# A change to a kernel

A Trainium2 kernel in raw Bass. Each change is traced through the code before it is run; then its result is given, and at the end why.

## The inputs

From the reference program:

~~~python
kernel_name = 'mk_gps_d1_gnn_r8_cc8d86'
~~~

The reference program's inputs, by name, type and shape:

~~~text
x: float32 [1250, 512]
src: int32 [41250]
dst: int32 [41250]
L0_gnn_lin_W: float32 [512, 512]
L0_gnn_lin_b: float32 [512]
L0_gnn_lin_a: float32 [512]
L0_gnn_conv_W1: float32 [2, 512, 512]
L0_gnn_conv_b1: float32 [2, 512]
L0_gnn_conv_a: float32 [2]
L0_gnn_conv_W2: float32 [2, 512, 512]
L0_gnn_conv_b2: float32 [2, 512]
L0_gnn_bn_gamma: float32 [2, 512]
L0_gnn_bn_beta: float32 [2, 512]
L0_mix_w_qkv: float32 [512, 1536]
L0_mix_w_out: float32 [512, 512]
L0_mix_b_out: float32 [512]
L0_mix_ln_scale: float32 [512]
L0_ffn_gfc1_w: float32 [512, 512]
L0_ffn_gfc1_b: float32 [512]
L0_ffn_gfc2_w: float32 [8, 512]
L0_ffn_gfc2_b: float32 [8]
L0_ffn_W1: float32 [256, 512]
L0_ffn_b1: float32 [256]
L0_ffn_W2: float32 [512, 256]
L0_ffn_b2: float32 [512]
L0_ffn_ln_g: float32 [512]
L0_ffn_ln_b: float32 [512]
L0_ffn_tv_W1: float32 [8, 256, 512]
L0_ffn_tv_b1: float32 [8, 256]
L0_ffn_tv_W2: float32 [8, 512, 256]
L0_ffn_tv_b2: float32 [8, 512]
L0_ffn_tv_ln_g: float32 [8, 512]
L0_ffn_tv_ln_b: float32 [8, 512]
~~~

## The kernel

This version passes the check below. Parts that the changes do not touch are left out, as marked.

~~~python
from contextlib import ExitStack
import concourse.bass as bass
from concourse import mybir
F32 = mybir.dt.float32
F16 = mybir.dt.float16
I32 = mybir.dt.int32
ALU = mybir.AluOpType
ACT = mybir.ActivationFunctionType
AX = mybir.AxisListType
N, D, H, F, E, L, EDGES = 1250, 512, 8, 256, 8, 2, 41250
DH = D // H
P = 125
# ... lines 13 to 15 left out
KB = D // 128
FB = F // 128
CH = 2 * P
J = N // CH
# ... lines 20 to 30 left out
OHS = 4 * KB * CH + 5 * D + 96
# ... lines 32 to 36 left out
TURN = {"xn": 0, "mix": HT, "bn": HT + 1, "x2": HT + 1 + 3 * L, "out": 2 * HT + 1 + 3 * L}
BN_PARTS = ((0, 2), (2, 3), (3, 4))
S_X, S_W, S_H, S_K, S_Q, S_M = 16.0, 256.0, 1 / 16, 256.0, 1024.0, 256.0
S_XW = 1 / (S_X * S_W)
COL = {}
for _name, _n in (("lin_b", 4), ("lin_a", 4), ("b1", 8), ("b2", 8), ("gamma", 8), ("beta", 8), ("conv_a", 2),
                  ("gfc1_b", 4), ("ffn_b1", 2), ("tv_b1", 16), ("gfc2_b", 8), ("gfc2_bc", 1)):
    COL[_name] = (sum(n for _, n in COL.values()), _n)
NCOL = sum(n for _, n in COL.values())
# ... lines 46 to 53 stand in the diff
Q_FIRST, KN_LAG = 7, 2
QV = [("q", _t) for _t in range(Q_FIRST)]
for _t in range(T):
    QV += [("v", _t)] + ([("q", Q_FIRST + _t)] if Q_FIRST + _t < T else [])
assert len(QV) == 2 * T and 2 * (Q_FIRST - KN_LAG) == T
USES = {
    "z": [("qv", 2 * T, "dve", 0), ("ctx", 2, "dve", 1), ("m", KB, "dve", 1)],
    "n": [("mix", T, "dve", 0), ("ffn2", T, "dve", 0)],
    "t": [("lin", 20, "act", 0), ("k", 20, "dve", 0), ("agg0", 20, "act", 0), ("down0", 20, "act", 0),
# ... lines 63 to 69 left out
def before(family, phase, who=None, high=False):
    total = 0
    for name, uses, by, hi in USES[family]:
        if name == phase:
            return total
        if (who is None or by == who) and (hi or not high):
            total += uses
# ... lines 77 to 85 left out
def first_window(phase):
    at = 0
    for name, n in WINDOWS.items():
        if name == phase:
            return at
        at += n
    raise KeyError(phase)
assert sum(WINDOWS.values()) == NWIN and J == HT
# ... lines 94 to 96 left out
def gps_block(nc, dram):
    with ExitStack() as ctx:
        def sb(name, shape, dt=F32):
            return ctx.enter_context(nc.sbuf_tensor(name, shape, dt))
        def sem(name):
            return ctx.enter_context(nc.semaphore(name))
        ps = ctx.enter_context(nc.psum_tensor("ps", [128, 8, 512], F32))
        def bank(family, slot):
            if family == "t":
                return ps[:, slot, 0:CH]
            return ps[:, {"z": 0, "n": 0, "x": 4, "y": 6}[family] + slot, :]
        x = sb("x", [P, T, D])
        r1 = sb("r1", [128, T * D])
        r2 = sb("r2", [128, T * D])
        r3 = sb("r3", [128, T * D])
        late = sb("late", [128, 2 * T * D + N * T // 2])
        r4, r5 = late[:, 0:T * D], late[:, T * D:2 * T * D]
        adj = late[0:P, 2 * T * D:].bitcast(F16).rearrange("p (h d) -> p h d", h=T)
# ... lines 115 to 129 left out
        mm = r5[:, 0:KB * D].bitcast(F16).rearrange("p (h k n) -> p h k n", h=2, k=KB)
# ... lines 131 to 133 left out
        hid_t = tr16(r2, FB)
        centred = nat32(r1)
        squares = r4[0:P, 0:2 * D].rearrange("p (b c) -> p b c", b=2)
        tv = late[:, 0:2 * E * KB * F].rearrange("p (w e n) -> p w e n", w=2, e=E)
        stage = sb("stage", [128, KB * D])
        wm32 = stage[:, :].rearrange("p (w n) -> p w n", w=2)
        wslot = sb("wslot", [128, SLOTS, 2, KB, D], F16)
        wm16 = wslot[:, 2].rearrange("p h k n -> p (h k n)").rearrange("p (w h n) -> p w h n", w=2, h=2)
        w1m = wm16[:, 0].rearrange("p h (k f) -> p h k f", k=KB)
        w2m = wm16[:, 1].rearrange("p h (k c) -> p h k c", k=FB)
        assert WEIGHTS.index("gate") % SLOTS == 0
        ohs = sb("ohs", [128, OHS], F16)
        oh_s = ohs[0:P, 0:2 * OH_S].rearrange("p (b c s) -> p b c s", b=2, c=WC)
        oh_d = ohs[0:P, 2 * OH_S:2 * (OH_S + OH_D)].rearrange("p (b c n) -> p b c n", b=2, c=WC)
# ... lines 148 to 155 stand in the diff
        lo_b = ohs[0:P, OHS - (T - LO_TILES) * N:].rearrange("p (h d) -> p h d", h=T - LO_TILES)
        ident = sb("ident", [128, 128])
        cols = sb("cols", [128, NCOL])
        rows = sb("rows", [P, 2, D])
        keys = sb("keys", [P, KEYS])
        sources = sb("sources", [P, KEYS, RUN], F16)
        heads = sb("heads", [P, KEYS])
        iota_mem = sb("iota", [P, 2 * D], F16)
        iota_d = iota_mem[:, 0:SPAN].rearrange("p (d h) -> p d h", h=T)
# ... lines 165 to 197 left out
        g_part, g_terms = stat[:, 64:64 + E], stat[:, 80:80 + E * KB].rearrange("p (e k) -> p e k", e=E)
        gcol = sb("gcol", [128, E])
        grow = heads[0:E, 0:P]
        b1m = sb("b1m", [128, FB])
        gfc2 = sb("gfc2", [128, KB, E])
        prep = late[:, 2 * T * D:]
# ... lines 204 to 210 left out
        lin_neg = prep[:, 3000:3000 + KB * CH].rearrange("p (m n) -> p m n", m=KB)
# ... lines 212 to 216 left out
        got_tvrow, got_wm, got_tv, got_ln = sem("got_tvrow"), sem("got_wm"), sem("got_tv"), sem("got_ln")
# ... lines 218 to 238 left out
        g_ready, g_col, g_vec, diag_ready, b1_done, b2_sum, b2_added, b2_split, b2_ready = sems(
            "g_ready", "g_col", "g_vec", "diag_ready", "b1_done", "b2_sum", "b2_added", "b2_split", "b2_ready")
        merged, pe_merged, wm_high, wm_split = sems("merged", "pe_merged", "wm_high", "wm_split")
# ... lines 242 to 272 left out
        def load_x(queue, pair):
            for lo, hi in ((0, P16), (P16, P)):
                queue.dma_start(x[lo:hi, 2 * pair:2 * pair + 2, :], dram["x"][lo:hi, 2 * pair:2 * pair + 2, :]).then_inc(got_x[pair], 16)
        block = ctx.enter_context(nc.Block())
        @block.sync
        def _(sp):
            load_x(sp, 0)
            sp.dma_start(stage[:, :], dram["w_lin"]).then_inc(got_w, 16)
            load_x(sp, 1)
            load_x(sp, 2)
            sp.dma_start(cols[:, :], dram["cols"]).then_inc(got_cols, 16)
            load_x(sp, 3)
            load_x(sp, 4)
            for lo, hi in ((0, P16), (P16, P)):
                sp.dma_start(ints[lo:hi], dram["edges"][lo:hi]).then_inc(got_edges, 16)
                sp.dma_start(heads_i[lo:hi], dram["heads"][lo:hi]).then_inc(got_edges, 16)
            sp.dma_start(gfc2[:, :, :], dram["gfc2"]).then_inc(got_tvrow, 16)
            for i, name in enumerate(WEIGHTS[1:], 1):
                if i == 1:
                    sp.wait_ge(lin_low, KB)
                else:
                    sp.wait_ge(w_split, i - 1)
                sp.dma_start(stage[:, :], dram["w_" + name]).then_inc(got_w, 16)
                if i == 1:
                    for lo, hi in ((0, P16), (P16, P)):
                        sp.dma_start(rows[lo:hi, 0:2, :], dram["mix_rows"][lo:hi]).then_inc(got_rows, 16)
            sp.wait_ge(mixed, T)
            sp.dma_start(rows[:, :, :], dram["ln_rows"][:, 0:2]).then_inc(got_ln, 16)
            sp.wait_ge(adj_ready, 1)
            sp.dma_start(b2_row, dram["ln_rows"][:, 2]).then_inc(got_ln, 16)
            sp.wait_ge(tmp_free, KB + KB * J * L)
            sp.dma_start(tvrow, dram["tv_rows"]).then_inc(got_tvrow, 16)
# ... lines 305 to 312 stand in the diff
                for lo, hi in ((0, P16), (P16, P)):
                    sp.dma_start(dram["out"][lo:hi, t, :], x2_nat[lo:hi, t, :]).then_inc(stored, 16)
            sp.wait_ge(stored, 32 * T)
        @block.tensor
        def _(pe):
            for f in USES:
                pe.sem_inc(free[f, "act"], RING[f])
                pe.sem_inc(free[f, "dve"], RING[f])
# ... lines 321 to 324 left out
            def window(phase, i):
# ... lines 326 to 328 left out
                _, at = nc.values_load_multi_w_load_instructions(
# ... lines 330 to 332 left out
                nc.tensor.matmul(ps[:, 6 + slot, 0:WK], zeros[:, :], iota_mem[:, 0:WK], start=True, stop=False)
                pe.wait_ge(oh_ready, w + 1)
                for c in range(WC):
                    mm_ = nc.tensor.matmul(ps[:, 6 + slot, bass.ds(at[c], SPAN)], oh_s[:, slot, c, :], oh_d[:, slot, c, :],
# ... lines 337 to 355 left out
            def down(layer):
                w = weight(f"down{layer}")
                with pe.Fori(0, BY_CHUNK) as j:
                    pe.wait_ge(tmp_free, KB + KB * J * layer + KB * j + KB)
                    product_chunk(f"down{layer}", w, a_t, j, bass.ts(j, CH))
                if layer:
                    pe.wait_ge(got_tvrow, 32)
                    for r in range(2):
                        wait_bank(pe, "x", "rows", r, r)
                        nc.tensor.matmul(bank("x", r)[0:P, :], ones[0:E, 0:P], tvrow[:, r, :], start=True, stop=True
                                         ).then_inc(full["x"], 1)
                for i, (m, j) in enumerate(DOWN):
                    if i >= ENDS:
                        pe.wait_ge(tmp_free, KB + KB * J * layer + KB * j + KB)
                        product(f"down{layer}", i, i % KB, w, m, a_t, slice(j * CH, (j + 1) * CH))
# ... lines 371 to 392 left out
            def flip_tile_to_t(family, phase, src, t):
                wait_bank(pe, family, phase, t, t % 2)
                for m in range(KB):
                    mm_ = nc.tensor.transpose(bank(family, t % 2)[:, m * P:(m + 1) * P],
                                              src[:, t, m * 128:(m + 1) * 128], ident[0:P, 0:P])
                mm_.then_inc(full[family], 1)
            def flip_tile_to_nat(family, phase, src, t, ready=None):
                wait_bank(pe, family, phase, t, t % 2)
                for m in range(KB):
                    if ready:
                        ready(m)
                    mm_ = nc.tensor.transpose(bank(family, t % 2)[0:P, m * 128:(m + 1) * 128],
                                              src[:, m, t * P:(t + 1) * P], ident[:, :])
# ... lines 406 to 470 left out
            for t in range(T):
# ... lines 472 to 480 left out
                if t == T - 4:
                    pe.wait_ge(chk_ready, 1)
                    nc.tensor.matmul(ps[0:1, 6, 0:2], ones[0:P, 0:1], chk[:, 0:2], start=True, stop=True).then_inc(chk_sum, 1)
# ... lines 484 to 491 left out
            def gather(layer, general):
# ... lines 493 to 500 left out
                if layer:
                    chunk_sums(0, slice(0, CH), [T - 1])
                with pe.Fori(layer, J) as j:
                    chunk_sums(j, bass.ts(j, CH), range(T))
            def layers(general):
                for layer in range(L):
# ... lines 507 to 509 left out
                    else:
                        wait_weight(pe, "up1")
                        for t in range(T + 2):
                            if t < T:
                                up_tile(1, t)
                            if t >= 2:
                                wait_done(pe, "x", "up1", t - 1)
                                for m in range(KB if t < T + 1 else 0):
                                    if t == 2:
                                        wait_bank(pe, "t", "agg1", m, m)
                                    add_tiles(1, m, [t - 2], lambda h: adj[:, h], slice(0, CH), start=True)
# ... lines 521 to 523 left out
            with pe.If(is_rare):
                with pe.Fori(0, NWIN) as w:
                    pe.wait_ge(g_low, w + 1)
                    nc.tensor.matmul(ps[0:P, 6, 0:WK], general[:, 2, 0:P], general[:, 2, P:], start=True, stop=False)
                    with pe.Fori(0, COLS // 2) as c:
                        pe.wait_ge(g_oh, w * (COLS // 2) + c + 2)
                        for b in range(2):
                            mm_ = nc.tensor.matmul(ps[0:P, 6, 0:WK], general[:, b, 0:P], general[:, b, P:],
                                                   start=False, stop=False)
                        mm_.then_inc(g_used, 1)
                    nc.tensor.matmul(ps[0:P, 6, 0:WK], general[:, 2, 0:P], general[:, 2, P:], start=False, stop=True
# ... lines 535 to 551 left out
            for g in range(HT):
                wait_done(pe, "x", "x2", 2 * g + 2)
                for m in range(KB):
                    product("gate", KB * g + m, m, weight("gate"), m, x2_t, slice(g * CH, (g + 1) * CH))
                    if m == 1 and g + 1 < HT:
                        flip_x2(g + 1)
                if g + 3 < HT:
                    flip_gnn(g + 3)
            pe.wait_ge(g_ready, 1)
            wait_bank(pe, "x", "g", 0, 0)
# ... lines 562 to 590 stand in the diff
            natural("ffn2", hid_t, w2m, blocks=FB, ready=lambda i: pe.wait_ge(tmp_free, KB + 2 * KB * J + J + i + 1),
# ... lines 592 to 598 stand in the diff
            def scale_weight(name):
                i = WEIGHTS.index(name)
                act.wait_ge(got_w, 16 * (i + 1))
                nc.scalar.activation(stage[:, :], stage[:, :], ACT.Copy, scale=S_W).then_inc(w_scaled, 1)
            def high_weight(name, scale=1.0):
                i = WEIGHTS.index(name)
                if scale == 1.0:
                    act.wait_ge(w_scaled, i - 1)
                else:
                    act.wait_ge(got_w, 16 * (i + 1))
                wait_slot(act, i)
                nc.scalar.activation(wslot[:, i % SLOTS, 0].rearrange("p k n -> p (k n)"), stage[:, :], ACT.Copy, scale=scale
# ... lines 611 to 614 left out
            def window(phase, i):
                w = first_window(phase) + i
                act.wait_ge(adj_full, w + 3)
                nc.scalar.activation(adj[:, :, w * WIN:(w + 1) * WIN], ps[0:P, 6 + w % 2, 0:WK].rearrange("p (d h) -> p h d", h=T),
                                     ACT.Copy, accum_out=adj_sum[:, w:w + 1]).then_inc(adj_freed, 1)
            def deviations(lo, hi, turn, rows_=P, scaled=0):
                act.wait_ge(var_ready, turn + 1)
                nc.scalar.activation(std[0:rows_, lo:hi], mv[0:rows_, lo:hi, 1], ACT.Sqrt,
                                     bias=eps[0:rows_, scaled:scaled + 1], scale=S_X ** -2 if scaled == 1 else 1.0
                                     ).then_inc(std_ready, 1)
            def high_tile_nat(family, phase, dst, scale, t, slot):
                wait_full(act, family, phase, t)
                nc.scalar.activation(dst[:, 0, t, :], bank(family, slot)[0:P, :], ACT.Copy, scale=scale
                                     ).then_inc(high[family], 1)
            def normalize(dst, src, t):
                nc.scalar.activation(dst[:, t, :], src[:, t, :], ACT.Identity, bias=shift[0:P, t:t + 1],
                                     scale=rstd[0:P, t:t + 1]).then_inc(ln_done, 1)
            def high_tile_t(phase, dst, t, scale=1.0):
                wait_full(act, "x", phase, t)
                nc.scalar.activation(dst[:, 0, :, t * P:(t + 1) * P],
                                     bank("x", t % 2)[:, 0:KB * P].rearrange("p (k n) -> p k n", k=KB), ACT.Copy,
                                     scale=scale).then_inc(high["x"], 1)
            def high_lin(m):
                act.wait_ge(got_w, 16)
                nc.scalar.activation(quarter(wslot[:, 0, 0].rearrange("p k n -> p (k n)"), m), quarter(stage[:, :], m), ACT.Copy,
                                     scale=S_W).then_inc(lin_high, 1)
            def lin_blocks(j, blocks):
                chunk = slice(j * CH, (j + 1) * CH)
                for m in blocks:
# ... lines 644 to 646 left out
                    nc.scalar.activation(lin_neg[:, m, :], bank("t", m), ACT.Relu, bias=lin_minus[:, m:m + 1], scale=-1 / S_W)
                    nc.scalar.activation(lin_t[:, m, chunk], bank("t", m), ACT.Relu, bias=lin_bias[:, m:m + 1], scale=1 / S_W
                                         ).then_inc(free["t", "act"], 1)
            def high_in(j, blocks):
                chunk = slice(j * CH, (j + 1) * CH)
                for m in blocks:
                    act.wait_ge(lin_out, KB * j + m + 1)
                    nc.scalar.activation(in_t[:, 0, m, chunk], lin_t[:, m, chunk], ACT.Copy).then_inc(in_high, 1)
# ... lines 655 to 699 left out
            for m in range(KB):
                nc.scalar.activation(k_t[:, m, :], k_t[:, m, :], ACT.Exp, bias=kneg[:, m:m + 1],
                                     accum_out=ksum[:, m:m + 1]).then_inc(k_exp, 1)
            for i, (kind, t) in enumerate(QV):
                if kind == "q":
# ... lines 705 to 708 left out
                    nc.scalar.activation(q_nat[:, t, :], q_nat[:, t, :], ACT.Exp, scale=S_XW).then_inc(q_exp, 1)
# ... lines 710 to 713 left out
                else:
                    wait_full(act, "z", "qv", i)
                    nc.scalar.activation(v_nat[:, 0, t, :], bank("z", i % 4)[0:P, :], ACT.Copy, scale=1 / S_W).then_inc(v_high, 1)
# ... lines 717 to 730 left out
            for p in range(KB):
                wait_full(act, "z", "m", p)
                nc.scalar.activation(mm[:, 0, p, :], bank("z", p), ACT.Identity, scale=krec[:, p:p + 1]).then_inc(high["z"], 1)
# ... lines 734 to 746 left out
            with act.If(is_rare):
                with act.Fori(0, NWIN) as w:
                    act.wait_ge(g_full, w + 1)
                    nc.scalar.activation(adj[:, :, bass.ts(w, WIN)], ps[0:P, 6, 0:WK].rearrange("p (d h) -> p h d", h=T),
                                         ACT.Copy).then_inc(g_high, 1)
            nc.scalar.preload_act_table(ACT.Sqrt)
            act.wait_ge(bias_ready, 1)
            def product_out(layer, j, m):
                wait_full(act, "t", f"agg{layer}", KB * j + m)
                act.wait_ge(tmp_free, KB * (J * layer + j) + m + 1)
                nc.scalar.activation(act_tmp[:, m, :], bank("t", m), ACT.Identity, bias=bias_a[:, KB * layer + m:KB * layer + m + 1],
                                     scale=S_H / S_X).then_inc(free["t", "act"], 1)
            def top(layer, j, m):
                act.wait_ge(prelu_out, KB * (J * layer + j) + m + 1)
                nc.scalar.activation(a_t[:, 0, m, j * CH:(j + 1) * CH], act_tmp[:, m, :], ACT.Copy).then_inc(hid_high, 1)
# ... lines 762 to 767 left out
            def hidden(i):
# ... lines 769 to 771 left out
                for out in (hid_t[:, 0, m, j * CH:(j + 1) * CH], act_tmp[:, i % KB, :]):
                    last = nc.scalar.activation(out, bank("t", i % KB), ACT.Relu, bias=b1m[:, m:m + 1], scale=1 / S_W)
                last.then_inc(free["t", "act"], 1)
            def scaled_chunk(g, lo=0, hi=KB):
                chunk = slice(g * CH, (g + 1) * CH)
                for m in range(lo, hi):
                    nc.scalar.activation(gnn_t[:, m, chunk], gnn_t[:, m, chunk], ACT.Identity, bias=bn_shift[:, m:m + 1],
                                         scale=bn_scale[:, m:m + 1]).then_inc(layer_out, 1)
            def high_in1(j, lo=0, hi=KB):
                chunk = slice(j * CH, (j + 1) * CH)
                for m in range(lo, hi):
                    nc.scalar.activation(in_t[:, 0, m, chunk], gnn_t[:, m, chunk], ACT.Relu, bias=bn_shift[:, m:m + 1],
                                         scale=bn_scale[:, m:m + 1]).then_inc(in_high, 1)
            for layer in range(L):
# ... lines 786 to 793 left out
                def down_out(lo, hi):
                    for i in range(lo, hi):
                        m, j = DOWN[i]
                        wait_full(act, "t", f"down{layer}", i)
                        nc.scalar.activation(gnn_t[:, m, j * CH:(j + 1) * CH], bank("t", i % KB), ACT.Identity,
                                             bias=col("b2", KB * layer + m), scale=1 / (S_W * S_H)).then_inc(free["t", "act"], 1)
# ... lines 800 to 838 left out
            def gate_out(g, lo, hi):
                for m in range(lo, hi):
                    wait_full(act, "t", "gate", KB * g + m)
                    nc.scalar.activation(bank("t", m), bank("t", m), ACT.Relu, bias=col("gfc1_b", m), scale=S_XW,
                                         accum_out=gsum[:, m, g:g + 1]).then_inc(free["t", "act"], 1)
# ... lines 844 to 853 left out
            high_x2(0)
            scaled_chunk(3)
            for g in range(HT):
                if g + 1 < HT:
                    normalize_x2(g + 1)
                gate_out(g, 0, 2)
                if g + 1 < HT:
                    high_x2(g + 1)
# ... lines 862 to 871 stand in the diff
                nc.scalar.activation(w1m[:, 0, :, columns], wm32[:, 0, :].rearrange("p (k f) -> p k f", k=KB)[:, :, columns],
                                     ACT.Copy, scale=S_W).then_inc(wm_high, 1)
            def high_w2(h):
                act.wait_ge(merged, merged_at(FB + h))
                part = slice(h * D, (h + 1) * D)
# ... lines 877 to 888 stand in the diff
                        act.wait_ge(centre_done, t + 1)
                        act.wait_ge(norm_ready, TURN["out"] + u + 1)
                        nc.scalar.activation(centred[:, t, :], centred[:, t, :], ACT.Copy, scale=rstd[0:P, t:t + 1]
                                             ).then_inc(ln_done, 1)
            for u, tiles in enumerate(UNITS):
                act.wait_ge(minus_ready, u + 1)
                for t in tiles:
                    last = nc.scalar.activation(squares[:, t % 2], x2_nat[:, t, :], ACT.Square, bias=row_minus[:, t:t + 1],
                                                accum_out=row_square[:, t:t + 1])
                last.then_inc(squared, 1)
                act.wait_ge(squared, u + 1)
                part = slice(tiles[0], tiles[-1] + 1)
                nc.scalar.activation(std[0:P, part], row_square[:, part], ACT.Sqrt, bias=eps[0:P, 2:3], scale=1 / D
# ... lines 902 to 905 left out
        def _(dve):
            steps = [0]
            def then(ins):
                ins.then_inc(dve_step, 1)
                steps[0] += 1
                dve.wait_ge(dve_step, steps[0])
            column = []
            def first_columns(w):
                _, at = nc.values_load_multi_w_load_instructions(
                    window_at[0:1, w:min(w + AT_ONCE, NWIN)], engines=[mybir.EngineType.DVE], min_val=0, max_val=COLS,
                    skip_runtime_bounds_check_because="a count of at most COLS heads, less one, and not below zero")
                column.extend(at)
            def window(phase, i):
                w = first_window(phase) + i
                slot, at = w % 2, column[w]
                dve.wait_ge(adj_full, w + 1)
                nc.vector.tensor_scalar(base[:, slot], heads[:, bass.ds(at, LOADED)], float(WK * w), float(WK * w + WK - SPAN),
                                        ALU.max, ALU.min).then_inc(base_ready, 1)
                nc.vector.tensor_tensor(oh_s[:, slot].rearrange("p c (s r) -> p c s r", r=RUN),
                                        iota_s.unsqueeze(1).to_broadcast([P, WC, 128 // RUN, RUN]),
                                        sources[:, bass.ds(at, WC), :].unsqueeze(2).to_broadcast([P, WC, 128 // RUN, RUN]),
                                        ALU.is_equal)
                dve.wait_ge(base_ready, w + 1)
                nc.vector.tensor_scalar(offsets[0:1, slot, :], base[0:1, slot], float(-WK * w), None, ALU.add
                                        ).then_inc(off_ready, 1)
                nc.vector.tensor_tensor(rel[:, slot], keys[:, bass.ds(at, WC)].unsqueeze(2).to_broadcast([P, WC, T]),
# ... lines 932 to 939 left out
            def low(out, src, hi, scale=1.0):
                if isinstance(scale, float) and scale == 1.0:
                    return nc.vector.tensor_tensor(out, src, hi, ALU.subtract)
                return nc.vector.scalar_tensor_tensor(out, src, scale, hi, ALU.mult, ALU.subtract)
            def low_tile_nat(family, phase, dst, scale, t, slot):
                wait_high(dve, family, phase, t)
                low(dst[:, 1, t, :], bank(family, slot)[0:P, :], dst[:, 0, t, :], scale).then_inc(free[family, "dve"], 1)
# ... lines 947 to 950 left out
            def normalizer(lo, hi, turn):
                dve.wait_ge(std_ready, turn + 1)
                then(nc.vector.reciprocal(rstd[0:P, lo:hi], std[0:P, lo:hi]))
                nc.vector.scalar_tensor_tensor(shift[0:P, lo:hi], mv[0:P, lo:hi, 0], -1.0, rstd[0:P, lo:hi], ALU.mult,
                                               ALU.mult).then_inc(norm_ready, 1)
            def pair_statistics(src, g):
                for t in (2 * g, 2 * g + 1):
                    last = nc.vector.bn_stats(stat[0:P, 6 * t:6 * t + 6], src[:, t, :])
                then(last)
                aggregate(2 * g, 2 * g + 2)
            def low_tile_t(phase, dst, t, scale=1.0):
                wait_high(dve, "x", phase, t)
                tile = slice(t * P, (t + 1) * P)
                low(dst[:, 1, :, tile], bank("x", t % 2)[:, 0:KB * P].rearrange("p (k n) -> p k n", k=KB), dst[:, 0, :, tile],
                    scale).then_inc(free["x", "dve"], 1)
# ... lines 966 to 978 left out
            def high_lin(m):
                dve.wait_ge(got_w, 16)
                then(nc.vector.tensor_scalar(quarter(wslot[:, 0, 0].rearrange("p k n -> p (k n)"), m), quarter(stage[:, :], m),
# ... lines 982 to 990 left out
            def lin_chunk(j):
                chunk = slice(j * CH, (j + 1) * CH)
                for m in range(KB):
                    wait_done(dve, "t", "lin", KB * j + m + 1)
                    nc.vector.scalar_tensor_tensor(lin_t[:, m, chunk], lin_neg[:, m, :], lin_minus[:, KB + m:KB + m + 1],
                                                   lin_t[:, m, chunk], ALU.mult, ALU.add).then_inc(lin_out, 1)
# ... lines 997 to 1012 left out
            nc.vector.tensor_scalar(lin_bias[:, :], col("lin_b", 0, KB), S_X, None, ALU.mult).then_inc(lin_neg_ready, 1)
# ... lines 1014 to 1039 left out
            nc.vector.tensor_scalar(first[:, 1:2], first[:, 1:2], -1.0, 0.0, ALU.add, ALU.max).then_inc(firsts, 1)
            nc.vector.tensor_scalar(tile_i, ints[:, 0, :], 1 / P, -0.496, ALU.mult, ALU.add).then_inc(dve_step, 1)
# ... lines 1042 to 1045 left out
            nc.vector.scalar_tensor_tensor(src_tile, src_tile, float(P), tile_i, ALU.is_ge, ALU.add).then_inc(dve_step, 1)
# ... lines 1047 to 1054 left out
            nc.vector.tensor_copy(window_at[:, :], ps[0:1, 7, 0:NWIN]).then_inc(window_ready, 1)
# ... lines 1056 to 1066 left out
            for j in range(J):
                for m in range(KB):
# ... lines 1069 to 1072 left out
                    nc.vector.tensor_scalar(k_t[:, m, j * CH:(j + 1) * CH], bank("t", m), S_XW, None, ALU.mult, ALU.max,
                                            accum_out=kmax[:, m, j:j + 1]).then_inc(free["t", "dve"], 1)
            wait_done(dve, "t", "k", 20)
            nc.vector.tensor_reduce(kneg[:, :], kmax[:, :, :], AX.X, ALU.max, negate=True).then_inc(k_max, 1)
# ... lines 1077 to 1127 left out
            for t in range(T):
# ... lines 1129 to 1136 left out
                if t == T - 5:
                    dve.wait_ge(adj_freed, 2 + NWIN)
                    nc.vector.tensor_reduce(chk[:, 0:1], adj_sum[:, :], AX.X, ALU.add)
                    nc.vector.tensor_scalar(stat[0:P, 64:64 + NWIN], adj_sum[:, :], F16_EXACT, None, ALU.is_ge, ALU.add,
                                            accum_out=chk[:, 1:2]).then_inc(chk_ready, 1)
# ... lines 1142 to 1178 left out
            def prelu_pair(layer, j, m):
                at = KB * (J * layer + j)
# ... lines 1181 to 1184 left out
                for q in (m, m + 1):
                    dve.wait_ge(neg_ready, at + q + 1)
                    nc.vector.scalar_tensor_tensor(act_tmp[:, q, :], act_tmp[:, q, :], 0.0, negative[:, q, :], ALU.max, ALU.add
                                                   ).then_inc(prelu_out, 1)
            def low_in1(j, lo=0, hi=KB):
                chunk = slice(j * CH, (j + 1) * CH)
                shifted = (negative, act_tmp)[j % 2]
                for m in range(lo, hi):
                    if j > 1:
                        dve.wait_ge(in_low, KB * (J + j - 2) + m + 1)
                    nc.vector.tensor_scalar(shifted[:, m, :], gnn_t[:, m, chunk], bn_scale[:, m:m + 1], bn_shift[:, m:m + 1],
                                            ALU.mult, ALU.add).then_inc(bn_out, 1)
# ... lines 1197 to 1201 left out
            def scaled_chunk(j, lo, hi):
                chunk = slice(j * CH, (j + 1) * CH)
                for m in range(lo, hi):
                    nc.vector.tensor_scalar(gnn_t[:, m, chunk], gnn_t[:, m, chunk], bn_scale[:, m:m + 1], bn_shift[:, m:m + 1],
                                            ALU.mult, ALU.add).then_inc(first_out, 1)
            def ln_rows():
                dve.wait_ge(got_ln, 32)
                then(nc.vector.tensor_scalar(rows[:, 0:2, :], rows[:, 0:2, :], 1 - LN_MERGE * E, None, ALU.mult))
                for r in range(2):
                    wait_full(dve, "x", "rows", r)
                    nc.vector.scalar_tensor_tensor(rows[:, r, :], bank("x", r)[0:P, :], LN_MERGE, rows[:, r, :], ALU.mult, ALU.add
                                                   ).then_inc(free["x", "dve"], 1)
            for layer in range(L):
                for j in range(J):
# ... lines 1216 to 1220 left out
                    if layer == 0 and j == 1:
                        then(last)
# ... lines 1223 to 1226 left out
                with dve.Fori(0, BY_CHUNK) as j:
                    for m in range(KB):
                        wait_done(dve, "t", f"down{layer}", KB * j + m + 1)
                        ins = nc.vector.bn_stats(bn_stat[:, m, bass.ts(j, 6)], gnn_t[:, m, bass.ts(j, CH)])
# ... lines 1231 to 1235 left out
                def spread(part):
                    lo, hi = BN_PARTS[part]
                    for i, (m, j) in enumerate(DOWN):
                        if i >= ENDS and lo <= m < hi:
                            wait_done(dve, "t", f"down{layer}", i + 1)
                            ins = nc.vector.bn_stats(bn_stat[:, m, 6 * j:6 * j + 6], gnn_t[:, m, j * CH:(j + 1) * CH])
                    then(ins)
# ... lines 1243 to 1245 left out
                def scales(part):
                    lo, hi = BN_PARTS[part]
                    dve.wait_ge(std_ready, turn + part + 1)
                    scale, shift_ = bn_scale[:, lo:hi], bn_shift[:, lo:hi]
                    then(nc.vector.reciprocal(scale, std[:, lo:hi]))
                    then(nc.vector.tensor_tensor(scale, scale, col("gamma", KB * layer + lo, hi - lo), ALU.mult))
                    then(nc.vector.tensor_tensor(shift_, mv[:, lo:hi, 0], scale, ALU.mult))
# ... lines 1253 to 1274 left out
            def add_gnn(g):
                for t in (2 * g, 2 * g + 1):
                    wait_full(dve, "y", "gnn", t)
                    nc.vector.scalar_tensor_tensor(x[:, t, :], bank("y", t % 2)[0:P, :], 0.0, x[:, t, :], ALU.max, ALU.add
# ... lines 1279 to 1285 left out
                dve.wait_ge(dve_step, steps[0])
                aggregate(2 * g, 2 * g + 2)
                normalizer(2 * g, 2 * g + 2, TURN["x2"] + g)
            add_gnn(0)
            normalizer_of(0)
            for g in range(HT):
                if g + 1 < HT:
                    add_gnn(g + 1)
                for t in (2 * g, 2 * g + 1):
# ... lines 1295 to 1300 stand in the diff
                                                gmean[:, :].unsqueeze(2).to_broadcast([128, KB, E]), ALU.mult, ALU.mult))
            nc.vector.tensor_reduce(g_part[:, :], g_terms[:, :, :], AX.X, ALU.add).then_inc(g_ready, 1)
# ... lines 1303 to 1333 stand in the diff
            add_pe_part(w1_part(wm32[:, 0, :], 0), ps[:, 6, :].rearrange("p (k f) -> p k f", k=KB), 1)
            scratch = stat[:, 0:FB * E].rearrange("p (f e) -> p f e", f=FB)
            then(nc.vector.tensor_tensor(scratch, col("tv_b1", 0, FB * E).rearrange("p (f e) -> p f e", f=FB),
                                         gcol[:, :].unsqueeze(1).to_broadcast([128, FB, E]), ALU.mult))
            then(nc.vector.tensor_reduce(b1m[:, :], scratch, AX.X, ALU.add))
# ... lines 1339 to 1361 stand in the diff
            def residual(u):
                for t in UNITS[u]:
                    wait_full(dve, "n", "ffn2", t)
                    nc.vector.scalar_tensor_tensor(x2_nat[:, t, :], bank("n", t % 2)[0:P, :], S_XW * S_X, x2_nat[:, t, :],
                                                   ALU.mult, ALU.add, accum_out=row_sum[:, t:t + 1]).then_inc(free["n", "dve"], 1)
                wait_done(dve, "n", "ffn2", UNITS[u][-1] + 1)
                part = slice(UNITS[u][0], UNITS[u][-1] + 1)
                nc.vector.tensor_scalar(row_minus[:, part], row_sum[:, part], -1 / D, None, ALU.mult).then_inc(minus_ready, 1)
            def centre(u):
                dve.wait_ge(minus_ready, u + 1)
                for t in UNITS[u]:
                    nc.vector.scalar_tensor_tensor(centred[:, t, :], x2_nat[:, t, :], row_minus[:, t:t + 1], rows[:, 0, :],
                                                   ALU.add, ALU.mult).then_inc(centre_done, 1)
            def finish_unit(u):
                dve.wait_ge(std_ready, TURN["out"] + u + 1)
                part = slice(UNITS[u][0], UNITS[u][-1] + 1)
# ... lines 1378 to 1380 left out
                for t in UNITS[u]:
                    if not pool_adds(t):
                        nc.vector.scalar_tensor_tensor(x2_nat[:, t, :], centred[:, t, :], rstd[0:P, t:t + 1], x[:, t, :],
                                                       ALU.mult, ALU.add).then_inc(out_dve, 1)
# ... lines 1385 to 1392 left out
        def _(pool):
            steps = [0]
            def then(ins):
                ins.then_inc(pool_step, 1)
                steps[0] += 1
                pool.wait_ge(pool_step, steps[0])
# ... lines 1399 to 1402 left out
            then(nc.gpsimd.memset(ident[:, :], 0.0))
            nc.gpsimd.affine_select(out=ident[:, :], in_=ident[:, :], compare_op=ALU.not_equal, fill=1.0, base=0,
# ... lines 1405 to 1412 left out
            def normalize(g):
                pool.wait_ge(norm_ready, TURN["xn"] + g + 1)
                for t in (2 * g, 2 * g + 1):
                    nc.gpsimd.tensor_scalar(xn_nat[:, t, :], x[:, t, :], mv[0:P, t, 0:1], rstd[0:P, t:t + 1], ALU.subtract, ALU.mult
                                            ).then_inc(ln_done, 1)
            def split_weight(name):
                i = WEIGHTS.index(name)
                pool.wait_ge(w_high, i)
                for k in range(KB):
                    last = nc.gpsimd.tensor_tensor(wslot[:, i % SLOTS, 1, k, :], stage[:, k * D:(k + 1) * D],
# ... lines 1423 to 1427 left out
            for j in range(J):
                for m in range(KB):
                    chunk = slice(j * CH, (j + 1) * CH)
# ... lines 1431 to 1435 left out
            with pool.Fori(0, T) as t_:
                pool.wait_ge(q_rec, t_ + 1)
                tile = q_nat[:, bass.ds(t_, 1), :].rearrange("p o (h d) -> p (o h) d", h=H)
                nc.gpsimd.tensor_tensor(tile, tile, qsum[:, bass.ds(t_, 1), :].rearrange("p o h -> p (o h)").unsqueeze(2)
                                        .to_broadcast([P, H, DH]), ALU.mult).then_inc(q_soft, 1)
            for name in ("down0", "up1", "down1"):
                split_weight(name)
            def low_prelu(layer, j):
                chunk = slice(j * CH, (j + 1) * CH)
# ... lines 1445 to 1448 left out
            def mix_tile(t):
                pool.wait_ge(ln_done, T + t + 1)
                then(nc.gpsimd.tensor_tensor(mix_nat[:, t, :], mix_nat[:, t, :], rows[:, 1, :], ALU.mult))
                nc.gpsimd.tensor_tensor(x[:, t, :], x[:, t, :], mix_nat[:, t, :], ALU.add).then_inc(mixed, 1)
# ... lines 1453 to 1464 left out
            nc.gpsimd.memset(b2_pair, 0.0)
            wait_done(pool, "x", "rows", 2)
            for t in range(T):
                pool.wait_ge(ln_done, 2 * T + t + 1)
                nc.gpsimd.tensor_tensor(x[:, t, :], x[:, t, :], rows[:, 1, :], ALU.add).then_inc(xb_ready, 1)
            def low_hidden(i):
                m, j = divmod(i, J)
                chunk = slice(j * CH, (j + 1) * CH)
# ... lines 1473 to 1479 stand in the diff
                                    ).then_inc(b2_split, 1)
            pool.wait_ge(b2_split, 1)
            nc.gpsimd.tensor_copy(b2_high, b2_row[0:2 * LOW_ROW, :]).then_inc(b2_split, 1)
            pool.wait_ge(b2_split, 2)
            nc.gpsimd.tensor_copy(b2_pair[0:1, :], b2_high[0:1, :]).then_inc(b2_ready, 1)
# ... lines 1485 to 1491 stand in the diff
                pool.wait_ge(ln_done, 3 * T + k + 1)
                nc.gpsimd.tensor_tensor(x2_nat[:, t, :], centred[:, t, :], x[:, t, :], ALU.add).then_inc(out_pool, 1)
def kernel(**inputs):
    import numpy as np
    import concourse.bacc as bacc
    from concourse.bass_utils import run_bass_kernel_spmd
    def arr(name):
        return np.asarray(inputs[name])
    def blocks(w):
        return np.ascontiguousarray(w.reshape(-1, 128, w.shape[-1]).transpose(1, 0, 2).reshape(128, -1))
    def columns(v):
        return v.reshape(-1, 128).T
    def spread(v, n):
        return np.broadcast_to(v, (n,) + v.shape)
# ... lines 1506 to 1510 left out
    gfc2_col[:E, 0] = gfc2_b
    weights = {
        "lin": arr(g + "lin_W").T, "q": qkv[:, 0:D], "k": qkv[:, D:2 * D], "v": qkv[:, 2 * D:], "out": arr(m + "w_out"),
# ... lines 1514 to 1517 left out
    arrays["x"] = np.ascontiguousarray(arr("x").reshape(T, P, D).transpose(1, 0, 2))
    arrays["edges"] = np.ascontiguousarray(np.stack([src.T, dst.T], 1))
    arrays["heads"] = np.ascontiguousarray(spread(dst[:, 0], NW))
    arrays["cols"] = np.ascontiguousarray(np.concatenate([
# ... lines 1522 to 1524 left out
        arr(f + "tv_b1").reshape(E, FB, 128).transpose(2, 1, 0).reshape(128, FB * E), spread(gfc2_b, 128), gfc2_col], 1))
# ... lines 1526 to 1528 left out
    arrays["gfc2"] = blocks(arr(f + "gfc2_w").T).reshape(128, KB, E)
    arrays["w_ffn"] = np.concatenate([blocks(arr(f + "W1").T), blocks(arr(f + "W2").T)], 1)
    arrays["tv"] = np.ascontiguousarray(np.stack(
        [np.stack([blocks(w.T) for w in arr(f + n)], 1) for n in ("tv_W1", "tv_W2")], 1))
    nc = bacc.Bacc("TRN2", target_bir_lowering=False, num_devices=1)
    dram = {n: nc.dram_tensor("in_" + n, a.shape, mybir.dt.from_np(a.dtype), kind="ExternalInput").ap()
            for n, a in arrays.items()}
    dram["out"] = nc.dram_tensor("out_0", (P, T, D), F32, kind="ExternalOutput").ap()
    gps_block(nc, dram)
    result = run_bass_kernel_spmd(nc, [{"in_" + n: a for n, a in arrays.items()}], core_ids=[0])
    return np.ascontiguousarray(result.results[0]["out_0"].transpose(1, 0, 2)).reshape(N, D)
~~~

## The check

Each version is built for the chip and then run in the instruction-level simulator with its race detector on. The run must end, and the outputs must be finite and agree with the reference within bounds. A version can fail by a data race, a semaphore race, a deadlock, NaN or inf, wrong values, a read of memory that it has not written, or a refusal by the build. The simulator fills memory that was never written with NaN and refuses most reads of bytes that still belong to an earlier tile.

## Change 1, to the kernel above

~~~diff
--- before.py
+++ after.py
@@ -46,8 +46,9 @@
 WEIGHTS = ["lin", "up0", "k", "q", "v", "out", "down0", "up1", "down1", "gate"]
 SLOTS = 3
 AT_ONCE = 5
-PE_EXPERTS = 4
-PE_SHARE = (4, 3, 4, 3)
+GROUP = 32
+GROUPS = 128 // GROUP
+SETS = E // GROUPS
 S_B, LOW_ROW = 64.0, 32
 WINDOWS = {"up0": 4, "k": 6, "v": 10, "mix": 5}
 UP_LAG, FIRSTS_AT, K_EVERY = 6, 2, 3
@@ -148,8 +149,12 @@
         act_tmp = ohs[:, 0:2 * KB * CH].bitcast(F32).rearrange("p (m n) -> p m n", m=KB)
         negative = ohs[:, 2 * KB * CH:4 * KB * CH].bitcast(F32).rearrange("p (m n) -> p m n", m=KB)
         tvrow = ohs[0:E, 2 * KB * CH:2 * KB * CH + 6 * D].bitcast(F32).rearrange("e (r c) -> e r c", r=3)
-        g_diag = ohs[:, 2 * KB * CH + 6 * D:2 * KB * CH + 6 * D + PE_EXPERTS * 256].bitcast(F32).rearrange(
-            "p (e n) -> p e n", e=PE_EXPERTS)
+        gate_at = 2 * KB * CH + 6 * D
+        def gate_tile(at, n):
+            return ohs[:, gate_at + at:gate_at + at + 2 * n].bitcast(F32)
+        g_stack = gate_tile(0, SETS * GROUP).rearrange("p (s i) -> p s i", s=SETS)
+        of_group, in_group = gate_tile(128, GROUP), gate_tile(192, GROUPS)
+        g_own, g_picked = gate_tile(208, SETS), gate_tile(224, E).rearrange("p (s e) -> p s e", s=SETS)
         b2_ones = ohs[:, OHS - 128:OHS]
         general = ohs[0:P, 0:3 * (P + WK)].rearrange("p (b n) -> p b n", b=3)
         lo_a = r1[0:P, 0:LO_TILES * N // 2].bitcast(F16).rearrange("p (h d) -> p h d", h=LO_TILES)
@@ -305,8 +310,11 @@
             sp.wait_ge(w_split, len(WEIGHTS) - 1)
             sp.dma_start(stage[:, :], dram["w_ffn"]).then_inc(got_wm, 16)
             sp.wait_ge(full["t"], before("t", "gate"))
+            grouped = dram["tv"].rearrange("(j i) w e n -> i w j e n", j=GROUPS)
             for w in range(2):
-                sp.dma_start(tv[:, w], dram["tv"][:, w]).then_inc(got_tv, 16)
+                for e in range(E):
+                    own, at = slice(e % GROUPS * GROUP, (e % GROUPS + 1) * GROUP), e // GROUPS * GROUPS
+                    sp.dma_start(tv[own, w, at:at + GROUPS, :], grouped[:, w, :, e, :]).then_inc(got_tv, 16)
             for t in range(T):
                 adder = out_pool if pool_adds(t) else out_dve
                 sp.wait_ge(adder, sum(pool_adds(u) == pool_adds(t) for u in range(t + 1)))
@@ -562,29 +570,30 @@
             nc.tensor.matmul(bank("x", 0)[:, 0:E], ones[:, :], g_part[:, :], start=True, stop=True).then_inc(full["x"], 1)
             wait_bank(pe, "x", "g", 1, 1)
             nc.tensor.matmul(bank("x", 1)[0:E, 0:P], g_part[:, :], ones[:, 0:P], start=True, stop=True).then_inc(full["x"], 1)
-            def merge_on_pe(bank_, part, share):
-                for k in range(PE_EXPERTS - share, PE_EXPERTS):
-                    pe.wait_ge(diag_ready, k + 1)
-                    last = nc.tensor.matmul(bank_, g_diag[:, k, :], part(E - PE_EXPERTS + k), start=(k == PE_EXPERTS - share),
-                                            stop=(k == PE_EXPERTS - 1))
+            def merge_on_pe(bank_, part):
+                for set_ in range(SETS):
+                    pe.wait_ge(diag_ready, set_ + 1)
+                    for j in range(GROUPS):
+                        last = nc.tensor.matmul(bank_[j * GROUP:(j + 1) * GROUP], g_stack[:, set_, :], part(GROUPS * set_ + j),
+                                                start=(set_ == 0), stop=(set_ == SETS - 1))
                 last.then_inc(pe_merged, 1)
             def merge_w1(bank_, m):
                 merge_on_pe(ps[:, bank_, :].rearrange("p (k f) -> p k f", k=KB),
-                            lambda e: tv[:, 0, e, :].rearrange("p (k f) -> p k f", k=KB)[:, :, m * 128:(m + 1) * 128], PE_SHARE[m])
+                            lambda e: tv[:, 0, e, :].rearrange("p (k f) -> p k f", k=KB)[:, :, m * 128:(m + 1) * 128])
             def merge_w2(bank_, h):
-                merge_on_pe(ps[:, bank_, :], lambda e: tv[:, 1, e, h * D:(h + 1) * D], PE_SHARE[FB + h])
-            pe.wait_ge(got_tv, 32)
+                merge_on_pe(ps[:, bank_, :], lambda e: tv[:, 1, e, h * D:(h + 1) * D])
+            pe.wait_ge(got_tv, 32 * E)
             wait_done(pe, "y", "gnn", T)
             merge_w1(6, 0)
-            pe.wait_ge(g_vec, 1)
-            nc.tensor.matmul(ps[0:P, 7, :], grow[:, :], tvrow[:, 2, :], start=True, stop=True).then_inc(b2_sum, 1)
-            merge_w1(5, 1)
+            merge_w1(4, 1)
             for m in range(FB):
                 pe.wait_ge(wm_split, m + 1)
                 for j in range(J):
                     product("ffn1", J * m + j, (J * m + j) % 4, w1m, m, x2_t, slice(j * CH, (j + 1) * CH))
                 if m == 0:
-                    merge_w2(4, 0)
+                    pe.wait_ge(g_vec, 1)
+                    nc.tensor.matmul(ps[0:P, 7, :], grow[:, :], tvrow[:, 2, :], start=True, stop=True).then_inc(b2_sum, 1)
+                    merge_w2(5, 0)
                     merge_w2(6, 1)
             pe.wait_ge(wm_split, FB + 2)
             pe.wait_ge(b2_ready, 2)
@@ -592,7 +601,7 @@
                     bias=lambda c: nc.tensor.matmul(bank("n", c)[0:P, :], b2_ones[:, 0:P], b2_pair[:, :],
                                                     start=True, stop=False))
         def merged_at(part):
-            return sum(2 * (E - n) + 1 for n in PE_SHARE[:part + 1])
+            return part + 1
         @block.scalar
         def _(act):
             nc.scalar.preload_act_table(ACT.Sqrt)
@@ -862,10 +871,6 @@
                 gate_out(g, 2, KB)
                 if g == 0:
                     scaled_chunk(4)
-            act.wait_ge(g_col, 1)
-            for k in range(PE_EXPERTS):
-                e = E - PE_EXPERTS + k
-                nc.scalar.activation(g_diag[:, k, :], ident[:, :], ACT.Copy, scale=gcol[:, e:e + 1]).then_inc(diag_ready, 1)
             def high_w1(part):
                 act.wait_ge(merged, merged_at(part))
                 columns = slice(part * 128, (part + 1) * 128)
@@ -877,12 +882,12 @@
                 nc.scalar.activation(wm16[:, 1, 0, part], wm32[:, 1, part], ACT.Copy, scale=S_W).then_inc(wm_high, 1)
             high_w1(0)
             act.wait_ge(b1_done, 1)
+            high_w1(1)
             for i in range(FB * J):
                 hidden(i)
-                if i == 1:
-                    high_w1(1)
-                if i in (J - 1, 2 * J - 2):
-                    high_w2(int(i > J))
+                if i == J - 1:
+                    high_w2(0)
+                    high_w2(1)
             def scale_unit(u):
                 for t in UNITS[u]:
                     if pool_adds(t):
@@ -1295,6 +1300,8 @@
                     low_tile_t("x2", x2_t, t)
                 if g + 1 < HT:
                     normalizer_of(g + 1)
+            then(nc.vector.tensor_reduce(of_group[:, :], ident[:, :].rearrange("p (e i) -> p i e", e=GROUPS), AX.X, ALU.add))
+            then(nc.vector.tensor_reduce(in_group[:, :], ident[:, :].rearrange("p (e i) -> p e i", e=GROUPS), AX.X, ALU.add))
             wait_done(dve, "t", "gate", 20)
             then(nc.vector.tensor_reduce(gmean[:, :], gsum[:, :, :], AX.X, ALU.add))
             then(nc.vector.scalar_tensor_tensor(g_terms[:, :, :].rearrange("p e k -> p k e"), gfc2[:, :, :], 1 / N,
@@ -1303,31 +1310,24 @@
             wait_full(dve, "x", "g", 0)
             nc.vector.tensor_tensor(gcol[:, :], bank("x", 0)[:, 0:E], col("gfc2_b", 0, E), ALU.add).then_inc(g_col, 1)
             dve.wait_ge(g_col, 1)
+            for set_ in range(SETS):
+                last = nc.vector.scalar_tensor_tensor(g_picked[:, set_, :], gcol[:, GROUPS * set_:GROUPS * (set_ + 1)], 1.0,
+                                                      in_group[:, :], ALU.mult, ALU.mult, accum_out=g_own[:, set_:set_ + 1])
+            then(last)
+            for set_ in range(SETS):
+                nc.vector.tensor_scalar(g_stack[:, set_, :], of_group[:, :], g_own[:, set_:set_ + 1], None, ALU.mult
+                                        ).then_inc(diag_ready, 1)
             dve.wait_ge(got_wm, 16)
-            dve.wait_ge(got_tv, 32)
-            half_done = [0]
-            def merge(total, task, experts):
-                halves = [(total[:, k:k + n], lambda e, k=k, n=n: task(e)[:, k:k + n])
-                          for n in [total.shape[1] // 2] for k in (0, n)]
-                for e in range(experts):
-                    for h, (out, part) in enumerate(halves):
-                        if e:
-                            dve.wait_ge(merged, half_done[0] + 2 * e + h - 1)
-                        nc.vector.scalar_tensor_tensor(out, part(e), gcol[:, e:e + 1], out, ALU.mult, ALU.add).then_inc(merged, 1)
-                half_done[0] += 2 * experts
-                dve.wait_ge(merged, half_done[0])
             def add_pe_part(total, bank_, n):
                 dve.wait_ge(pe_merged, n)
                 nc.vector.tensor_tensor(total, bank_, total, ALU.add).then_inc(merged, 1)
-                half_done[0] += 1
-                dve.wait_ge(merged, half_done[0])
+                dve.wait_ge(merged, n)
             def w1_part(ap, part):
                 return ap.rearrange("p (k f) -> p k f", k=KB)[:, :, part * 128:(part + 1) * 128]
             def low_w1(part):
                 dve.wait_ge(wm_high, part + 1)
                 low(w1m[:, 1, :, part * 128:(part + 1) * 128], w1_part(wm32[:, 0, :], part),
                     w1m[:, 0, :, part * 128:(part + 1) * 128], S_W).then_inc(wm_split, 1)
-            merge(w1_part(wm32[:, 0, :], 0), lambda e: w1_part(tv[:, 0, e, :], 0), E - PE_SHARE[0])
             wait_full(dve, "x", "g", 1)
             nc.vector.tensor_scalar(grow[:, :], bank("x", 1)[0:E, 0:P], cols[0:E, COL["gfc2_bc"][0]:COL["gfc2_bc"][0] + 1], None,
                                     ALU.add).then_inc(g_vec, 1)
@@ -1339,23 +1339,17 @@
             low_w1(0)
             then(nc.vector.tensor_tensor(b1m[:, :], b1m[:, :], col("ffn_b1", 0, FB), ALU.add))
             nc.vector.tensor_scalar(b1m[:, :], b1m[:, :], S_X, None, ALU.mult).then_inc(b1_done, 1)
-            merge(w1_part(wm32[:, 0, :], 1), lambda e: w1_part(tv[:, 0, e, :], 1), E - PE_SHARE[1])
-            add_pe_part(w1_part(wm32[:, 0, :], 1), ps[:, 5, :].rearrange("p (k f) -> p k f", k=KB), 2)
+            add_pe_part(w1_part(wm32[:, 0, :], 1), ps[:, 4, :].rearrange("p (k f) -> p k f", k=KB), 2)
+            low_w1(1)
             dve.wait_ge(b2_sum, 1)
             nc.vector.tensor_tensor(b2_row[0:2 * LOW_ROW, :], ps[0:2 * LOW_ROW, 7, :], b2_row[0:2 * LOW_ROW, :], ALU.add
                                     ).then_inc(b2_added, 1)
-            low_w1(1)
             def half(h):
                 return slice(h * D, (h + 1) * D)
-            def merge_w2(h):
-                merge(wm32[:, 1, half(h)].rearrange("p (k n) -> p k n", k=2),
-                      lambda e: tv[:, 1, e, half(h)].rearrange("p (k n) -> p k n", k=2), E - PE_SHARE[FB + h])
             def low_w2(h):
                 dve.wait_ge(wm_high, FB + h + 1)
                 low(wm16[:, 1, 1, half(h)], wm32[:, 1, half(h)], wm16[:, 1, 0, half(h)], S_W).then_inc(wm_split, 1)
-            merge_w2(0)
-            add_pe_part(wm32[:, 1, half(0)], ps[:, 4, :], FB + 1)
-            merge_w2(1)
+            add_pe_part(wm32[:, 1, half(0)], ps[:, 5, :], FB + 1)
             low_w2(0)
             add_pe_part(wm32[:, 1, half(1)], ps[:, 6, :], FB + 2)
             low_w2(1)
@@ -1473,7 +1467,7 @@
                 wait_done(pool, "t", "ffn1", i + 1)
                 nc.gpsimd.tensor_tensor(hid_t[:, 1, m, chunk], act_tmp[:, i % KB, :], hid_t[:, 0, m, chunk], ALU.subtract
                                         ).then_inc(tmp_free, 1)
-            for i in range(2):
+            for i in range(J):
                 low_hidden(i)
             pool.wait_ge(b2_added, 1)
             nc.gpsimd.tensor_scalar(b2_row[0:2 * LOW_ROW, :], b2_row[0:2 * LOW_ROW, :], S_B, 1.0, ALU.mult, ALU.mult
@@ -1485,7 +1479,7 @@
             nc.gpsimd.tensor_tensor(b2_pair[LOW_ROW:LOW_ROW + 1, :], b2_row[LOW_ROW:LOW_ROW + 1, :],
                                     b2_high[LOW_ROW:LOW_ROW + 1, :], ALU.subtract).then_inc(b2_ready, 1)
             pool.wait_ge(b2_ready, 2)
-            for i in range(2, FB * J):
+            for i in range(J, FB * J):
                 low_hidden(i)
             pool.wait_ge(xb_ready, T)
             for k, t in enumerate(u for u in range(T) if pool_adds(u)):
~~~

### Trace

1. The diff, in order.
 - Constants: GROUP=32, GROUPS=4 and SETS=2 replace PE_EXPERTS and PE_SHARE.
 - `ohs`: g_diag gives way to g_stack, of_group, in_group, g_own and g_picked.
 - sync: the tv load becomes 16 DMAs in a grouped layout, on got_tv.
 - PE: merges use column tiles; banks become 6, 4, 5, 6; the b2 matmul moves after the first ffn1 block.
 - merged_at becomes part+1.
 - ACT: the g_diag writes and the g_col wait go; high_w1 and high_w2 move.
 - DVE: two reductions of ident, g_own, g_stack; the expert merges go; low_w1(1) moves before b2.
 - Pool: five low_hidden calls, not two, precede the b2 split.

2. Space in `ohs`. OHS = 4·4·250 + 2560 + 96 = 6656 halfwords. gate_at = 2000 + 3072 = 5072, exactly where tvrow ends. g_stack takes 5072..5200, of_group 5200..5264, in_group 5264..5272, g_own 5280..5284, g_picked 5296..5312. All are disjoint, even offsets suit the F32 view, and b2_ones starts at 6528. The old g_diag covered 5072..6096, so nothing live during the merge can sit there.

3. of_group and in_group are written earlier than g_diag was, before `wait_done(dve, "t", "gate", 20)`. Could `lo_b`, at the end of `ohs`, still be read by the gathers? The two reductions follow `low_tile_t("x2", x2_t, t)` for t=9, which waits on ACT's high, which waits on PE flips queued after the layers. PE matmuls complete in program order, so the last gather is over.

4. The tv layout. Host tv is [128, 2, 8, 1024]. For e=5: own = 32..63, at = 4; tv[32+i, w, 4+j] receives row 32j+i of expert 5. Both sides are [32, 4, 1024]. e=0 fills partitions 0..31, slots 0..3; e=7 fills 96..127, slots 4..7. All 128 partitions × 8 slots are written for both w, and the partition step stays in dim 0 of the SBUF side. Increments are 16·16 = 256; PE waits `got_tv, 32 * E` = 256, the full total, so partial counts of several DMAs cannot satisfy it. The Trainium skill's DMA page makes only the full count a completion signal.

5. Does the load overwrite live bytes? tv is late[0:16384], the same range as before, after the same `full["t"]` wait. Later, `squares` writes late[0:1024] after minus_ready, which needs ffn2, queued behind all merges on PE.

6. Gate values. ident is 128×128. The view "p (e i) -> p i e" summed over e gives of_group[p,i] = 1 when p%32 = i. The other view gives in_group[p,e] = 1 when p//32 = e. g_own[p,s] is the accumulator of gcol[p,4s+e]·in_group[p,e]. For p=70, s=1, the products are 0, 0, g[6], 0, whose sum is g[6]. `accum_out` with second op MULT must add; `residual` uses the same instruction with ADD for row_sum, which does not settle it. The ScalarTensorTensor accumulator rule is not spelled out in the Trainium skill; nothing printed shows a product, and this remains a residue of doubt.

7. Ordering of those values. Each reduction is in `then`; the second g_own is in `then(last)` before g_stack reads g_own as a pointer scalar, so the same-engine hazard has its wait. gcol is covered by `dve.wait_ge(g_col, 1)`. ident came from Pool and PE transposed with it long before, whose results DVE waited for. g_stack raises diag_ready to 1, then 2; PE waits 1 and 2.

8. The merge product. Set 0, j=0: stationary g_stack[:,0,:] is [128,32], moving part(0) is [128,4,128], or 512 columns, output partitions 0..31. Row i' is sum over g of g[g]·W_g[i']. Middle trip, set 0, j=2: slot 2 holds rows 64..95, output 64..95. Last trip, set 1, j=3: slot 7, output 96..127, adding experts 4..7. All eight experts reach each row once, matching the host weight plus the gated sum.

9. Does start=True on j=1..3 clear its neighbours' bits? Four groups are open in one bank. The Trainium skill's PSUM page gives the zero region as bank × written quadrants, so each start clears only its own 32 partitions, and set 1 adds. Different column tiles may share a bank; all use K=128, hence one row tile. Start partitions 0/32/64/96 are the permitted column tiles.

10. Bank 6 first use comes after `wait_done(pe, "y", "gnn", T)`. Bank 4 held the g column product; DVE's gcol read precedes diag_ready, already awaited in merge_w1(6,0). Bank 5 held the g row; `pe.wait_ge(g_vec, 1)` now precedes merge_w2(5,0), covering DVE's grow read. Bank 6 reuse by merge_w2(6,1) follows wm_split ≥ 1, and low_w1(0) comes after the addition that read bank 6. Bank 7 is written after gnn is done. ffn1 uses 0..3 only. No pair is left unordered.

11. Counts. pe_merged: 1 = bank 6, 2 = bank 4, 3 = bank 5, 4 = bank 6. DVE's add_pe_part uses 1, 2, FB+1=3, FB+2=4 with those banks. merged rises to 1..4 and merged_at gives 1, 2, 3, 4. Each semaphore has one ordered producer. The removed seeding merges did not initialise wm32: it holds w_ffn, covered by got_wm.

12. Is there a cycle? DVE: grow, add 1, low_w1(0) on wm_high 1, b1_done, add 2, low_w1(1) on wm_high 2, then b2_sum. ACT: high_w1(0), b1_done, high_w1(1) on merged 2, hidden(0..4). Neither needs b2. PE's fifth product needs bank 0 freed by hidden(0), which runs after high_w1(1). Hidden(4) needs slot 0 of act_tmp released by low_hidden(0), and Pool runs 0..4 before b2_added. PE then issues b2 and both w2 merges. DVE goes on to b2_added, add 3, low_w2(0), add 4.

13. ACT's `high_w2(0)` waits merged 3, `high_w2(1)` merged 4. Between them DVE's low_w2(0) waits wm_high 3, from high_w2(0), so it advances. Pool finishes b2 from b2_added, then low_hidden(5..9), each after its own hidden; ACT's hidden(5..9) follow high_w2(1). PE's m=1 needs wm_split 2; ffn2 needs 4 and b2_ready 2. Everything drains.

14. Removed waits, apart from those on merged inside DVE's deleted expert merges: ACT's g_col and DVE's got_tv. ACT now reaches merged only after DVE's gate work, and DVE no longer reads tv directly; its PSUM reads follow pe_merged.

15. Forecast: no ordering, bank or count fault is found. The riskiest new access is the reuse of bank 4 for merge_w1, closed by `pe.wait_ge(diag_ready, set_ + 1)`; the remaining doubt is the accumulator's operation in step 6. A pass is expected.

Verdict before the run: it passes the check (chance of passing: 83 in 100).

### Result

The version passed the check. It also gave the right result on a Trainium2 chip.

## Why change 1 passed

A near version failed with a data race:

~~~text
PsumBankConflict: PSUM bank conflict (core 0): PE WRITE(ps) and the earlier DVE READ(ps) both use PSUM bank 5, partitions 0-31, and nothing orders them: the earlier instruction is DVE instruction #636 and engine PE is only synchronized with DVE instructions through #635.
[cut]
~~~

From that version to this one:

~~~diff
--- before.py
+++ after.py
@@ -586,5 +586,5 @@
             wait_done(pe, "y", "gnn", T)
             merge_w1(6, 0)
-            merge_w1(5, 1)
+            merge_w1(4, 1)
             for m in range(FB):
                 pe.wait_ge(wm_split, m + 1)
@@ -594,5 +594,5 @@
                     pe.wait_ge(g_vec, 1)
                     nc.tensor.matmul(ps[0:P, 7, :], grow[:, :], tvrow[:, 2, :], start=True, stop=True).then_inc(b2_sum, 1)
-                    merge_w2(4, 0)
+                    merge_w2(5, 0)
                     merge_w2(6, 1)
             pe.wait_ge(wm_split, FB + 2)
@@ -1340,5 +1340,5 @@
             then(nc.vector.tensor_tensor(b1m[:, :], b1m[:, :], col("ffn_b1", 0, FB), ALU.add))
             nc.vector.tensor_scalar(b1m[:, :], b1m[:, :], S_X, None, ALU.mult).then_inc(b1_done, 1)
-            add_pe_part(w1_part(wm32[:, 0, :], 1), ps[:, 5, :].rearrange("p (k f) -> p k f", k=KB), 2)
+            add_pe_part(w1_part(wm32[:, 0, :], 1), ps[:, 4, :].rearrange("p (k f) -> p k f", k=KB), 2)
             low_w1(1)
             dve.wait_ge(b2_sum, 1)
@@ -1350,5 +1350,5 @@
                 dve.wait_ge(wm_high, FB + h + 1)
                 low(wm16[:, 1, 1, half(h)], wm32[:, 1, half(h)], wm16[:, 1, 0, half(h)], S_W).then_inc(wm_split, 1)
-            add_pe_part(wm32[:, 1, half(0)], ps[:, 4, :], FB + 1)
+            add_pe_part(wm32[:, 1, half(0)], ps[:, 5, :], FB + 1)
             low_w2(0)
             add_pe_part(wm32[:, 1, half(1)], ps[:, 6, :], FB + 2)
~~~

The easiest place to break was PSUM bank 5. DVE reads it late, in `nc.vector.tensor_scalar(grow[:, :], bank("x", 1)[0:E, 0:P], ...)`, and only that instruction raises `g_vec`. Before the change, `pe.wait_ge(g_vec, 1)` stood ahead of `merge_w1(5, 1)`. The change moves that wait behind the first `ffn1` block.

The near version kept `merge_w1(5, 1)` without it. By then PE had waited only for `diag_ready` 2, raised by the last `g_stack` write, which DVE issues before the `grow` read. The message reports a PE write and DVE read #636 on bank 5, partitions 0-31, with PE synchronized only through #635. It does not name the source lines. The `grow` read is likely #636: it touches partitions 0..7, and the j=0 product writes 0..31.

This version puts the second w1 merge in bank 4. Its earlier reader is the `gcol` addition, which precedes `dve.wait_ge(g_col, 1)`, the `g_stack` writes and `diag_ready`. Bank 5 is written next by `merge_w2(5, 0)`, after `pe.wait_ge(g_vec, 1)`. Both matching `add_pe_part` calls moved too.

The deciding rule is the PSUM page's: accesses by two engines to one bank and 32-partition quadrant must be ordered. The message enforces it.

The trace in hindsight. The forecast was right. Step 10 decided it: it orders bank 4 through `diag_ready` and bank 5 through `g_vec`, the very pair that failed in the near version. Step 15 names bank 4 as the riskiest access; the near run shows that bank 5 was the sensitive one, which step 10 had already closed.

Step 3 rests on left-out lines for the gathers and the x2 flips, and step 12 for the `act_tmp` wait inside `hidden`. The simulator pass and the correct chip result together settle step 6's doubt: the accumulated `g_own` gave usable gate values, as a product would have left zeros.

To carry over. When a change moves a wait later on the PE queue, list every PSUM bank written between its old and new place, and find for each the last reader on another engine and a remaining wait that covers that exact read.
